# A change to a kernel

A Trainium2 kernel in raw Bass. Each change is traced through the code before it is run; then its result is given, and at the end why.

## The inputs

The reference program's inputs, by name, type and shape:

~~~text
x: float32 [4, 128, 512]
ctx_512: float32 [4, 2048, 256]
L0_xattn_Wq: float32 [512, 512]
L0_xattn_bq: float32 [512]
L0_xattn_Wk: float32 [256, 512]
L0_xattn_bk: float32 [512]
L0_xattn_Wv: float32 [256, 512]
L0_xattn_bv: float32 [512]
L0_attn_D: float32 [512]
L0_attn_Lambda_re: float32 [64]
L0_attn_Lambda_im: float32 [64]
L0_attn_log_dt: float32 [512]
L0_attn_W_re: float32 [512, 64]
L0_attn_W_im: float32 [512, 64]
L0_ffn_w_gate: float32 [512, 8]
L0_ffn_b_gate: float32 [8]
L0_ffn_W1: float32 [8, 512, 2048]
L0_ffn_b1: float32 [8, 2048]
L0_ffn_W2: float32 [8, 2048, 512]
L0_ffn_b2: float32 [8, 512]
~~~

## The kernel

This version passes the check below. Parts that the changes do not touch are left out, as marked.

~~~python
from contextlib import ExitStack
import concourse.bass as bass
from concourse import mybir
F32 = mybir.dt.float32
F32R = mybir.dt.float32r
I32 = mybir.dt.int32
U32 = mybir.dt.uint32
ALU = mybir.AluOpType
ACT = mybir.ActivationFunctionType
AX = mybir.AxisListType.X
P = 128
NB, LQ, D = 4, 128, 512
LK, DC = 2048, 256
NS = 64
NE, DM = 8, 2048
DCH, CCH, MCH = D // P, DC // P, DM // P
KCH = LK // P
NQ = 4
KPQ = KCH // NQ
AH, BL = 16, 8
HG = P // AH
# ... lines 22 to 28 stand in the diff
HN = 1024 // CT
HC = HN // P
EPS = 1e-5
# ... lines 32 to 35 left out
for _name, _n in (("ident", P), ("ones", P), ("cos_f", P), ("sin_f", P), ("cos_t", P), ("sin_t", P),
                  ("pick", P + BL - 1), ("own", HG), ("token", NB), ("earlier", P), ("iota", P), ("blocks", NB), ("rank_e", NE),
                  ("before_e", (NE + 1) * NE)):
# ... lines 39 to 50 stand in the diff
FILLS += [(S_BANK[j], ("s", 0, j)) for j in range(NQ)] + [(T0, ("qb", 1))]
for _b in range(NB - 1):
    for _j in range(NQ):
        FILLS += [((T1, T2)[_j % 2], ("pT", _b, _j)), (S_BANK[_j], ("s", _b + 1, _j))]
    FILLS.append((O_BANK, ("pv", _b)))
    if _b:
        FILLS += [(T0, ("anT", _b - 1)), (T0, ("av", _b - 1))]
FILLS += [(T1, ("pT", 3, 0)), (T2, ("pT", 3, 1)), (T0, ("anT", 2)), (T1, ("pT", 3, 2)), (O_BANK, ("pv", 3)),
          (T2, ("pT", 3, 3)), (T0, ("av", 2)), (T0, ("anT", 3)), (T0, ("av", 3))]
FILLS += [((*S_BANK, T1, T2)[_f % 6], ("k1", _f)) for _f in range(K1)]
FILLS += [(T1, ("uc", 0)), (T2, ("us", 0)), (T0, ("k2",)), (S_BANK[2], ("uc", 1)), (S_BANK[3], ("us", 1)),
# ... lines 62 to 68 stand in the diff
for _bank, _what in FILLS:
    FILL_COUNT[_bank] += 1
    FILL_NO[_what] = (_bank, FILL_COUNT[_bank])
def perceiver_layer(nc, x, ctx, ctx_turned, wq_t, wkb_t, bkq, wv, bv, log_dt, w_ri, lam, d_skip,
                    w_gate, b_gate, w1, b1, w2, b2, times, tables, out):
    sorted_rows = nc.dram_tensor("sorted_rows", ((NB + 1) * P, D + 2), F32, kind="Internal").ap()
    with ExitStack() as stack:
        def sb(name, shape, dt=F32):
            return stack.enter_context(nc.sbuf_tensor(name, shape, dt))
        def sem(name):
            return stack.enter_context(nc.semaphore(name))
        bank = stack.enter_context(nc.psum_tensor("bank", [P, 8, 512], F32))
        def next_at():
            return -(-nc.sbuf_base // 32) * 32
        ring_at = next_at()
# ... lines 84 to 92 stand in the diff
        hbuf = sb("hbuf", [P, 1024])
        late = sb("late", [P, 5 * D])
        kfreq = late[:, 0:2 * D].rearrange("p (k h) -> p k h", k=2)
        wri = late[:, 2 * D:4 * D].rearrange("p (k h) -> p k h", k=2)
        dt_sb = late[:, 4 * D:5 * D]
        xs_t = late[:].rearrange("p (c n) -> p c n", c=DCH)
        small_at = next_at()
        small = sb("small", [P, 1024])
        tab = sb("tab", [P, TABLE_COLS])
        cols = sb("cols", [P, COLS])
        icols = sb("icols", [P, 24], I32)
        def table(name):
            lo, hi = TABLES[name]
            return tab[:, lo:hi]
        ident, ones = table("ident"), table("ones")
# ... lines 108 to 132 left out
        def steps_of(first, last):
            return slice(HG * first, HG * last)
# ... lines 135 to 137 left out
        xn2_t = wri[:, 1, :].rearrange("p (c n) -> p c n", c=DCH)
        wv_sb = hbuf[:].rearrange("p (c n) -> p c n", c=CCH)
        round_v = small[:].rearrange("p (a h) -> p a h", h=D)
        by_group = small[:].rearrange("p (g n) -> p g n", n=2 * HG)
        pad_rows = work[:, 0:D + 2]
        k_time = small[:, 0:D]
# ... lines 144 to 150 stand in the diff
        w_lo = nc.alloc_sbuf_tensor_at("w_lo", [P, 4, 2, 512], F32R, offset=ring_at + 9 * 16384)
        k_hi = w_hi[:].rearrange("p a b n -> p (a b) n")
        k_lo = nc.alloc_sbuf_tensor_at("k_lo", [P, BL, D], F32R, offset=ring_at + 6 * 16384)
# ... lines 154 to 158 left out
        def col(n):
            _next[0] += n
            assert _next[0] <= COLS
            return cols[:, _next[0] - n:_next[0]]
        lam_c, decay, times_c = col(2), col(1), col(AH + BL + 3)
        step_l, phase_c = times_c[:, 0:AH + BL], times_c[:, AH + BL:]
        step_mag, step_ph = col(AH + BL), step_l
        bn6, mv = col(6), col(2 * NB)
        rstd, var_eps, m_half = col(NB), col(NB), col(NB)
        bkq_sb = col(2 * DCH).rearrange("p (e k) -> p e k", k=2)
        bkq_prod, bkq_sum = col(DCH), col(1)
        qbias, wqb, q_bk = col(3), col(DCH), col(NB)
        row_stats, nbias = col(2 * NB * NQ), col(NB)
        qmax, rsum = row_stats[:, 0:NB * NQ], row_stats[:, NB * NQ:]
# ... lines 173 to 180 stand in the diff
            return tab[:, rt0 + i:rt0 + i + n]
        lmax = route(0, 4)
        lsub = route(4, 32).rearrange("p (b e) -> p b e", e=NE)
        first = route(36, 32).rearrange("p (b e) -> p b e", e=NE)
        hot_2d = route(68, 32)
        hot = hot_2d.rearrange("p (b e) -> p b e", e=NE)
        fmax = route(100, 4)
        psum_e = route(104, 4)
        prob = x_ext[:, :, D:D + 1].rearrange("p b o -> p (b o)")
        token = x_ext[:, :, D + 1:D + 2].rearrange("p b o -> p (b o)").bitcast(U32)
        rt1 = TABLES["sin_f"][0]
        lexp = tab[:, rt1:rt1 + 32].rearrange("p (b e) -> p b e", e=NE)
        nwin = tab[:, rt1 + 32:rt1 + 40]
        cum9 = tab[:, rt1 + 40:rt1 + 49]
        slot_e = tab[:, rt1 + 57:rt1 + 89].rearrange("p (b e) -> p b e", e=NE)
        slot = tab[:, rt1 + 89:rt1 + 93]
        rt2 = TABLES["cos_t"][0]
        cum_prod = tab[:, rt2:rt2 + 72].rearrange("p (e f) -> p e f", f=NE)
        slot_k = tab[:, rt2 + 72:rt2 + 88].rearrange("p (b k) -> p b k", b=NB)
        off9 = tab[:, rt2 + 88:rt2 + 97]
        rt3 = TABLES["sin_t"][0]
        seq_before = tab[:, rt3:rt3 + (NB + 1) * NE].rearrange("p (b e) -> p b e", e=NE)
        win_i = icols[:, 0:NE + 1]
        off_i = icols[:, 9:17]
        row_i = icols[:, 17:21].bitcast(U32)
        wg_sb = sb("wg_sb", [P, DCH, NE])
        bg_sb = sb("bg_sb", [P, NE])
        d_sb = kfreq[0:1, 1, :]
        filled = [sem(f"bank{k}_filled") for k in range(8)]
        drained = [sem(f"bank{k}_drained") for k in range(8)]
        place_loaded = [sem(f"place{k}_loaded") for k in range(NSLOT)]
        params_loaded, tab_loaded = sem("params_loaded"), sem("tab_loaded")
        x_loaded = [sem(f"x{b}_loaded") for b in range(NB)]
        bkq_loaded = sem("bkq_loaded")
        wq_loaded = [sem(f"wq{d}_loaded") for d in range(DCH)]
        qk_loaded, wri_loaded = sem("qk_loaded"), sem("wri_loaded")
# ... lines 217 to 223 stand in the diff
        a_mags_ready, b_mags_ready, a_mags_used = sem("a_mags_ready"), sem("b_mags_ready"), sem("a_mags_used")
        coarse_start = sem("coarse_start")
        a_phase_ready, b_phase_ready = sem("a_phase_ready"), sem("b_phase_ready")
# ... lines 227 to 237 left out
        windows_ready, rows_ready = sem("windows_ready"), sem("rows_ready")
        onehot_ready, pad_ready = sem("onehot_ready"), sem("pad_ready")
        xw_ready = sem("xw_ready")
        stages_done = sem("stages_done")
        h_copied = [sem(f"h{s}_copied") for s in range(2)]
        t_filled = [sem(f"t{s}_filled") for s in range(2)]
        h_biased = [sem(f"h{s}_biased") for s in range(2)]
        h_relu = [sem(f"h{s}_relu") for s in range(2)]
# ... lines 246 to 252 stand in the diff
            return ring[:, weight_place(j), :] if weight_place(j) < RING else work[:]
        def weight_count(j):
            return j // NSLOT + (3 if weight_place(j) < NB else 1)
        def after_fill(eng, what):
            b, n = FILL_NO[what]
            eng.wait_ge(filled[b], n)
        def after_read(eng, what):
            b, n = FILL_NO[what]
            eng.wait_ge(drained[b], n)
        def may_fill(eng, what):
            b, n = FILL_NO[what]
            if n > 1:
                eng.wait_ge(drained[b], n - 1)
            return bank[:, b, :]
        def did_fill(ins, what):
            ins.then_inc(filled[FILL_NO[what][0]], 1)
        def may_read(eng, what):
            after_fill(eng, what)
            return bank[:, FILL_NO[what][0], :]
        def did_read(ins, what):
            ins.then_inc(drained[FILL_NO[what][0]], 1)
        def sorted_tokens(eng, c, copy):
            src = may_read(eng, ("xs", c))
            did_read(copy(xs_t[:, c, 0:NB * P], src), ("xs", c))
        def window_row(offset, i):
            return nc.s_assert_within(offset + i * TW, 0, NB * P,
                                      skip_runtime_bounds_check_because="windows cover only the tokens there are")
        def first_layer(e, s):
            return weight_room(UNITS * e + s).rearrange("p (d m) -> p d m", d=DCH)
        def second_layer(e, s):
            return weight_room(UNITS * e + 2 + s).rearrange("p (m n) -> p m n", m=8)
        block = stack.enter_context(nc.Block())
        @block.sync
        def _(sp):
            sp.dma_start(dt_sb, log_dt.partition_broadcast(P)).then_inc(params_loaded, 16)
            sp.dma_start(wk_sb, wkb_t.rearrange("(e p) c -> p e c", p=P)).then_inc(qk_loaded, 16)
            def load_wq(d):
                sp.dma_start(wq_sb[:, :, d * P:(d + 1) * P],
                             wq_t[:, d * P:(d + 1) * P].rearrange("(e p) c -> p e c", p=P)).then_inc(wq_loaded[d], 16)
            def load_x(b):
                sp.dma_start(x_sb[:, b, :], x[b * P:(b + 1) * P, :]).then_inc(x_loaded[b], 16)
# ... lines 294 to 301 left out
            sp.dma_start(tab[:], tables).then_inc(tab_loaded, 16)
            def load_turned(b):
                sp.dma_start(ctx_t[b], ctx_turned[b].rearrange("(c p) n -> p c n", p=P)) \
                    .then_inc(place_loaded[2 * (b % 2)], 16)
            def load_context(b):
                sp.dma_start(ring[:, 2 * (b % 2) + 1, :], ctx[b].rearrange("(p k) c -> p (k c)", p=P)) \
# ... lines 308 to 310 left out
            sp.dma_start(wv_sb, wv.rearrange("(c p) n -> p c n", p=P)).then_inc(wv_loaded, 16)
            load_turned(1)
            load_context(1)
            after_fill(sp, ("bias",))
            sp.dma_start(wri, w_ri.rearrange("k n h -> n k h")).then_inc(wri_loaded, 16)
            sp.dma_start(d_sb, d_skip).then_inc(d_loaded, 16)
            after_fill(sp, ("s", 0, NQ - 1))
            load_turned(2)
            after_fill(sp, ("s", 1, NQ - 1))
            load_turned(3)
            after_fill(sp, ("pv", 0))
            load_context(2)
            after_fill(sp, ("pv", 1))
            load_context(3)
            def load_unit(j):
                e, u = divmod(j, UNITS)
# ... lines 327 to 333 left out
                sp.dma_start(dst, src).then_inc(place_loaded[weight_place(j)], 16)
            for j in range(NSLOT):
# ... lines 336 to 363 stand in the diff
            act.dma_start(times_c, times).then_inc(params_loaded, 16)
            act.dma_start(bkq_sb, bkq.rearrange("(e p) k -> p e k", p=P)).then_inc(bkq_loaded, 16)
            act.dma_start(wg_sb[:], w_gate.rearrange("(c p) e -> p c e", p=P)).then_inc(gate_loaded, 16)
            act.dma_start(bg_sb[:], b_gate.partition_broadcast(P)).then_inc(gate_loaded, 16)
# ... lines 368 to 372 left out
            def turns(first, last):
                for i in range(first, last):
# ... lines 375 to 378 left out
                    ins = act.activation(dst, heads(dt_sb), ACT.Identity, scale=step_ph[:, i:i + 1], bias=shift)
# ... lines 380 to 392 left out
            def weights_copy(d):
                src = may_read(act, ("wqk", d))
                act.activation(wqk[:, d, :], src[:, 0:DC], ACT.Identity)
                did_read(act.activation(wqb[:, d:d + 1], src[:, DC:DC + 1], ACT.Identity), ("wqk", d))
            def turned_rows(b):
                src = may_read(act, ("xnT", b))
                did_read(act.activation(xn1_t[:, :, b * P:(b + 1) * P], src.rearrange("p (c n) -> p c n", c=DCH),
                                        ACT.Identity), ("xnT", b))
# ... lines 401 to 405 left out
            src = may_read(act, ("bias",))
            did_read(act.activation(qbias, src[:, 0:3], ACT.Identity), ("bias",))
            a_sines(0)
            after_read(act, ("bias",))
            src = may_read(act, ("q", 0))
            did_read(act.activation(q_t[:, 0, :], src, ACT.Identity, bias=qbias[:, 0:1]), ("q", 0))
# ... lines 412 to 416 left out
            def softmax_exp(b, j):
                if j == 0:
                    act.wait_ge(rmax_ready, b + 1)
                if b > 0:
                    after_fill(act, ("pT", b - 1, j))
                src = may_read(act, ("s", b, j))
                did_read(act.activation(probs[:, j * 512:(j + 1) * 512], src, ACT.Exp,
                                        bias=nbias[:, b:b + 1], accum_out=rsum[:, NQ * b + j:NQ * b + j + 1]),
                         ("s", b, j))
            def turned_gate_rows(b):
                src = may_read(act, ("x2T", b))
                if b > 0:
                    after_fill(act, ("lg", b - 1))
                did_read(act.activation(xn2_t, src.rearrange("p (c n) -> p c n", c=DCH), ACT.Identity), ("x2T", b))
            def a_magnitudes(first, last):
                act.wait_ge(step_mag_ready, 1)
                for step in range(first, last):
# ... lines 434 to 441 left out
            def b_magnitudes(first, last):
                act.wait_ge(a_mags_used, 3 if first >= 4 else 4)
                for k in range(first, last):
                    if k == 0:
                        act.wait_ge(wri_loaded, 16)
                        act.activation(b_tab[0:NS, 0, :], wri[0:NS, 0, :], ACT.Identity)
                        ins = act.activation(b_tab[NS:P, 0, :], wri[NS:P, 1, :], ACT.Identity, scale=-1.0)
# ... lines 449 to 452 left out
            def turned_probs(b, j):
                src = may_read(act, ("pT", b, j))
                if b > 0:
                    after_fill(act, ("pv", b - 1))
                did_read(act.activation(probs_t[:, KPQ * j:KPQ * j + KPQ, :],
                                        src.rearrange("p (k n) -> p k n", k=KPQ), ACT.Identity),
# ... lines 459 to 504 left out
            act.activation(pick_r[:], table("pick"), ACT.Identity).then_inc(pick_ready, 1)
            after_fill(act, ("pv", 3))
            for q in range(K1 // 2):
                for f in (2 * q, 2 * q + 1):
                    after_read(act, ("k1", f))
                n = D * 2 // K1
                act.activation(k_hi[:, :, n * q:n * (q + 1)], k_parts[:, :, n * q:n * (q + 1)], ACT.Identity) \
                    .then_inc(k_hi_ready, 1)
            src = may_read(act, ("k3", 1))
            did_read(act.activation(kfreq[:, 1, :], src, ACT.Identity), ("k3", 1))
            def rows_high(b):
                act.wait_ge(xn2_ready, b + 1)
                act.activation(xn2_hi[b], xn2[:, b, :], ACT.Identity).then_inc(xn2_hi_ready, 1)
            for b in range(NB):
                turned_gate_rows(b)
                rows_high(b)
            after_fill(act, ("k3", 1))
# ... lines 522 to 551 stand in the diff
                    offset = act.value_load(off_i[0:1, e:e + 1], min_val=0, max_val=NB * P)
                with act.If(bounds[e] < bounds[e + 1]):
                    with act.Fori(bounds[e], bounds[e + 1]) as w:
# ... lines 555 to 565 stand in the diff
            def link(ins):
                steps[0] += 1
                ins.then_inc(dve_step, 1)
# ... lines 569 to 572 left out
            dve.tensor_scalar(step_mag, step_l, decay, -1.0, ALU.mult, ALU.mult).then_inc(step_mag_ready, 1)
            dve.tensor_scalar(step_ph, step_l, lam_c[:, 1:2], 1.0 / TWO_PI, ALU.mult, ALU.mult) \
                .then_inc(step_ph_ready, 1)
            def phases(turns, whole, n, ready):
# ... lines 577 to 579 left out
                link(dve.tensor_scalar(whole, turns, ROUND, ROUND, ALU.add, ALU.subtract))
                dve.tensor_tensor(turns, whole, turns, ALU.subtract).then_inc(ready, 1)
            def a_phases(i):
                first, last = max(2 * i, 1), 2 * i + 2
                phases(a_tab[:, :, steps_of(first, last)], by_group[:, :, steps_of(0, last - first)], i + 1, a_phase_ready)
            def b_phases(i):
                first, last = max(2 * i, 1), 2 * i + 2
                phases(b_sin1[:, first:last, :], round_v[:, 0:last - first, :], AH // 2 + i + 1, b_phase_ready)
            def b_turned(i):
                dve.wait_ge(b_phase_ready, i + 1)
                dve.wait_ge(rows_sent, 32)
                here = b_sin1[:, max(2 * i, 1):2 * i + 2, :]
                dve.scalar_tensor_tensor(out=b_sin2[:, max(2 * i, 1):2 * i + 2, :], in0=here, scalar=-0.25, in1=here,
                                         op0=ALU.is_lt, op1=ALU.add).then_inc(b_turned_ready, 1)
            norms = [0]
            def norm_stats(tiles):
                first = max(norms[0] - 1, 0) % NB
                norms[0] += 1
                for i, t in enumerate(tiles, first):
                    if norms[0] == 1:
                        dve.wait_ge(x_loaded[t], 16)
                    link(dve.bn_stats(bn6, x_sb[:, t, :]))
                    link(dve.bn_aggr(mv[:, 2 * i:2 * i + 2], bn6))
                var = mv.rearrange("p (t k) -> p t k", k=2)[:, first:first + len(tiles), 1:2]
                dve.tensor_scalar(var_eps[:, first:first + len(tiles)].unsqueeze(2), var, EPS, None, ALU.add) \
                    .then_inc(var_ready, 1)
                return norms[0], first
            def normalized(which, tiles, dst, ready):
                number, first = which
                dve.wait_ge(rstd_ready, number)
                for i, t in enumerate(tiles):
                    k = first + i
                    ins = dve.tensor_scalar(dst[i], x_sb[:, t, :], mv[:, 2 * k:2 * k + 1], rstd[:, k:k + 1],
                                            ALU.subtract, ALU.mult)
# ... lines 614 to 617 left out
            link(dve.tensor_tensor(bkq_prod, bkq_sb[:, :, 0], bkq_sb[:, :, 1], ALU.mult))
            dve.tensor_reduce(bkq_sum, bkq_prod, AX, ALU.add).then_inc(bkq_ready, 1)
            a_phases(1)
            normalized(which, range(NB), [xn1[:, b, :] for b in range(NB)], xn1_ready)
            for b in (0, 2):
                src = may_read(dve, ("xnT", b))
                did_read(dve.tensor_copy(xn1_t[:, :, b * P:(b + 1) * P], src.rearrange("p (c n) -> p c n", c=DCH)),
# ... lines 625 to 629 left out
            after_read(dve, ("bias",))
            src = may_read(dve, ("q", 1))
            did_read(dve.tensor_scalar(q_t[:, 1, :], src, qbias[:, 1:2], None, ALU.add), ("q", 1))
# ... lines 633 to 635 left out
            src = may_read(dve, ("qb", 0))
            did_read(dve.tensor_scalar(q_bk[:, 0:1], src[:, 0:1], qbias[:, 2:3], None, ALU.add), ("qb", 0))
            def quarter_max(b, j):
                src = may_read(dve, ("s", b, j))
                return dve.tensor_reduce(qmax[:, NQ * b + j:NQ * b + j + 1], src, AX, ALU.max)
            def row_bias(b):
                link(dve.tensor_reduce(rmax, qmax[:, NQ * b:NQ * b + NQ], AX, ALU.max))
                link(dve.tensor_tensor(rmax_q, rmax, q_bk[:, b:b + 1], ALU.add))
                dve.tensor_tensor(nbias[:, b:b + 1], q_bk[:, b:b + 1], rmax_q, ALU.subtract).then_inc(rmax_ready, 1)
            def a_table(i):
# ... lines 646 to 648 left out
                rows = a_tab[:, :, steps_of(4 * i + first, 4 * i + 4)]
                dve.tensor_tensor(rows, rows, a_mags[i][:, :, steps_of(first, 4)], ALU.mult).then_inc(a_mags_used, 1)
            def fine(i):
                return slice(max(4 * i, 1), 4 * i + 4)
            def b_weighted(i, k):
# ... lines 654 to 656 left out
                return dve.tensor_tensor(sines, sines, wri[:, k, :].unsqueeze(1).to_broadcast([P, sines.shape[1], D]),
                                         ALU.mult)
            def b_sum(i):
                rows = fine(i)
                return dve.tensor_tensor(b_sin1[:, rows, :], b_sin1[:, rows, :], b_sin2[:, rows, :], ALU.add)
            def b_table(i):
                rows = fine(i)
                dve.wait_ge(b_mags_ready, 2 - i)
                dve.tensor_tensor(b_tab[:, rows, :], b_tab[:, rows, :], b_sin1[:, rows, :], ALU.mult) \
                    .then_inc(b_tab_ready, 1)
            def kernel_part(f):
                own = table("own").unsqueeze(1).unsqueeze(1).to_broadcast([P, 4, BL, HG])
                src = may_read(dve, ("k1", f)).rearrange("p (g b two h) -> p g b two h", g=4, b=BL, two=2)
# ... lines 670 to 673 left out
                did_read(dve.tensor_tensor(dst, src[:, :, :, two, :], own, ALU.mult), ("k1", f))
            def part_heads(q):
                n = D * 2 // K1
                return slice(n * q, n * (q + 1))
# ... lines 678 to 682 left out
            def kernel_in_time():
                src = may_read(dve, ("k2",))
# ... lines 685 to 727 left out
                did_read(dve.tensor_tensor(logits[:, b, :], src[:, 0:NE], bg_sb[:], ALU.add), ("lg", b))
# ... lines 729 to 836 left out
            after_read(dve, ("lg", 3))
            link(dve.tensor_reduce(lmax, logits, AX, ALU.max))
            link(dve.tensor_tensor(first, logits, per_e(lmax), ALU.is_equal))
            link(dve.tensor_tensor(first, first, table("rank_e").unsqueeze(1).to_broadcast([P, NB, NE]), ALU.mult))
            link(dve.tensor_reduce(fmax, first, AX, ALU.max))
            dve.tensor_tensor(hot, first, per_e(fmax), ALU.is_equal).then_inc(hot_ready, 1)
            dve.tensor_tensor(lsub, logits, per_e(lmax), ALU.subtract).then_inc(lsub_ready, 1)
            link(dve.memset(seq_before[:, 0, :], 0.0))
            src = may_read(dve, ("route",))
            ranks = src[:, 0:NB * NE].rearrange("p (b e) -> p b e", e=NE)
            seq_counts = src[:, NB * NE:2 * NB * NE].rearrange("p (b e) -> p b e", e=NE)
            for b in range(NB):
                link(dve.tensor_tensor(seq_before[:, b + 1, :], seq_before[:, b, :], seq_counts[:, b, :], ALU.add))
            counts = seq_before[:, NB, :]
            did_read(dve.tensor_tensor(slot_e, seq_before[:, 0:NB, :], ranks, ALU.add), ("route",))
            before = table("before_e").rearrange("p (e f) -> p e f", f=NE)
            link(dve.tensor_tensor(cum_prod, before, counts.unsqueeze(1).to_broadcast([P, NE + 1, NE]), ALU.mult))
            link(dve.tensor_reduce(off9, cum_prod, AX, ALU.add))
            dve.tensor_scalar(nwin, counts, TW / 2 - 0.5, 1.0 / TW, ALU.add, ALU.mult)
            after_read(dve, ("route",))
            link(dve.tensor_tensor(slot_e, slot_e, off9[:, 0:NE].unsqueeze(1).to_broadcast([P, NB, NE]), ALU.add))
            link(dve.tensor_tensor(slot_e, slot_e, hot, ALU.mult))
            link(dve.tensor_reduce(slot, slot_e, AX, ALU.add))
# ... lines 860 to 866 left out
            link(dve.tensor_scalar(nwin, nwin, ROUND, None, ALU.add))
            link(dve.tensor_scalar(nwin, nwin, ROUND, None, ALU.subtract))
            link(dve.tensor_tensor(cum_prod, before, nwin.unsqueeze(1).to_broadcast([P, NE + 1, NE]), ALU.mult))
            link(dve.tensor_reduce(cum9, cum_prod, AX, ALU.add))
            dve.tensor_copy(win_i, cum9).then_inc(windows_ready, 1)
# ... lines 872 to 889 stand in the diff
                bias = b1_sb[:, e, 8 * s:8 * s + 8].rearrange("p (j c) -> p c j", j=CT).unsqueeze(3)
                dve.wait_ge(t_filled[s], w + 1)
                src = bank[:, T_BANK[s], 0:HN].rearrange("p (c j n) -> p c j n", c=HC, j=CT)
# ... lines 893 to 932 stand in the diff
                tiles = slice(0, NB) if k == 1 else slice((k - 2) % NB, (k - 2) % NB + 1)
                pool.wait_ge(var_ready, k)
# ... lines 935 to 939 left out
            for i in range(2):
                rows = slice(i * P // 2, (i + 1) * P // 2)
                pool.dma_start(sorted_rows[NB * P:, :][rows], pad_rows[rows]).then_inc(rows_sent, 16)
# ... lines 943 to 947 left out
            for b in range(NB):
                pool.wait_ge(xn1_ready, b + 1)
                pool.dma_start(x_sb[:, b, :], bv.partition_broadcast(P), accum_op=ALU.add).then_inc(bias_added_to[b], 16)
            for k in range(1, 2 * NB + 1):
                inverse_root(k + 1)
# ... lines 953 to 958 stand in the diff
            pool.wait_ge(windows_ready, 2)
            windows = pool.value_load(win_i[0:1, NE:NE + 1], min_val=0, max_val=MAXW)
            pool.tensor_tensor(rstd, m_half, m_half, ALU.mult).then_inc(send_turn, 1)
            with pool.Fori(0, windows) as w:
                pool.wait_ge(y_summed, CT * w + 3 * CT)
                pool.wait_ge(rows_sent, 16 * w + 32)
                pool.wait_ge(send_turn, w + 1)
                pool.tensor_tensor(rstd, m_half, m_half, ALU.mult).then_inc(send_turn, 1)
                pool.indirect_dma_start(out, bass.IndirectOffsetOnAxis(ap=out_token, axis=0), y_out, None,
                                        bounds_check=NB * LQ - 1, oob_is_err=False).then_inc(rows_sent, 16)
            pool.wait_ge(rows_sent, 16 * windows + 32)
        @block.tensor
        def _(pe):
            def col_slice(c):
# ... lines 973 to 979 stand in the diff
                pe.wait_ge(wq_loaded[d], 16)
                for e in range(DCH):
                    ins = pe.matmul(dst[:, 0:DC + 2], wq_sb[:, e, col_slice(d)], wk_sb[:, e, 0:DC + 2],
                                    start=e == 0, stop=e == DCH - 1)
                did_fill(ins, ("wqk", d))
            pe.wait_ge(tab_loaded, 16)
            for b in range(NB):
                dst = may_fill(pe, ("xnT", b))
                pe.wait_ge(xn1_ready, b + 1)
                for c in range(DCH):
                    ins = pe.transpose(dst[:, col_slice(c)], xn1[:, b, col_slice(c)], ident)
                did_fill(ins, ("xnT", b))
            dst = may_fill(pe, ("bias",))
            pe.wait_ge(bkq_loaded, 16)
            for c in range(CCH):
                for e in range(DCH):
                    pe.matmul(dst[:, c:c + 1], wk_sb[:, e, col_slice(c)], bkq_sb[:, e, 1:2],
                              start=e == 0, stop=e == DCH - 1)
            pe.wait_ge(bkq_ready, 1)
            did_fill(pe.matmul(dst[:, 2:3], ones, bkq_sum, start=True, stop=True), ("bias",))
            for d in range(DCH):
                after_read(pe, ("wqk", d))
            for b in range(NB):
                after_read(pe, ("xnT", b))
            for c in range(CCH):
                dst = may_fill(pe, ("q", c))
                for d in range(DCH):
                    ins = pe.matmul(dst, wqk[:, d, col_slice(c)], xn1_t[:, d, :], start=d == 0, stop=d == DCH - 1)
                did_fill(ins, ("q", c))
            def key_bias(k, batches):
                dst = may_fill(pe, ("qb", k))
                for b in batches:
                    for d in range(DCH):
                        ins = pe.matmul(dst[:, b:b + 1], xn1_t[:, d, col_slice(b)], wqb[:, d:d + 1],
                                        start=d == 0, stop=d == DCH - 1)
                did_fill(ins, ("qb", k))
            key_bias(0, (0,))
            def scores(b, j):
                dst = may_fill(pe, ("s", b, j))
                if j == 0:
                    pe.wait_ge(place_loaded[2 * (b % 2)], 16 * (b // 2 + 1))
                for c in range(CCH):
                    if b == 0 and j == 0:
                        after_read(pe, ("q", c))
                    ins = pe.matmul(dst, q_t[:, c, col_slice(b)], ctx_t[b][:, c, 512 * j:512 * (j + 1)],
                                    start=c == 0, stop=c == CCH - 1)
                did_fill(ins, ("s", b, j))
            def turn_probs(b, j):
                after_read(pe, ("s", b, j))
                dst = may_fill(pe, ("pT", b, j))
                for k in range(KPQ):
                    ins = pe.transpose(dst[:, col_slice(k)], probs[:, col_slice(KPQ * j + k)], ident)
                did_fill(ins, ("pT", b, j))
            def probs_context(b, quarters=range(NQ)):
                for j in quarters:
                    if j == 0:
                        may_fill(pe, ("pv", b))
                        pe.wait_ge(place_loaded[2 * (b % 2) + 1], 16 * (b // 2 + 1))
                    dst = bank[:, O_BANK, 0:DC]
                    after_read(pe, ("pT", b, j))
                    for k in range(KPQ * j, KPQ * j + KPQ):
                        ins = pe.matmul(dst, probs_t[:, k, :], ctx_sb[b][:, k, :], start=k == 0, stop=k == KCH - 1)
                    if j == NQ - 1:
                        did_fill(ins, ("pv", b))
            def kernel_products(f):
                dst = may_fill(pe, ("k1", f))
# ... lines 1046 to 1049 left out
                did_fill(ins, ("k1", f))
            def kernel_in_time():
                dst = may_fill(pe, ("k2",))
                pe.wait_ge(d_loaded, 16)
                pe.matmul(dst, ident[0:1, :], d_sb, start=True, stop=False)
# ... lines 1055 to 1062 left out
                did_fill(ins, ("k2",))
            def kernel_in_frequency():
                after_read(pe, ("k2",))
                for i in range(2):
                    dst = may_fill(pe, ("k3", i))
                    did_fill(pe.matmul(dst, table(("cos_f", "sin_f")[i]), k_time, start=True, stop=True), ("k3", i))
            def turn_values(b):
                dst = may_fill(pe, ("anT", b))
                after_read(pe, ("pv", b))
                for c in range(CCH):
                    ins = pe.transpose(dst[:, col_slice(c)], an[:, col_slice(c)], ident)
                did_fill(ins, ("anT", b))
            def values(b):
                dst = may_fill(pe, ("av", b))
                pe.wait_ge(wv_loaded, 16)
                after_read(pe, ("anT", b))
                for c in range(CCH):
                    ins = pe.matmul(dst, an_t[:, c, :], wv_sb[:, c, :], start=c == 0, stop=c == CCH - 1)
                did_fill(ins, ("av", b))
            def to_frequency(b):
                pe.wait_ge(u_ready, b + 1)
                for what, name in ((("uc", b), "cos_f"), (("us", b), "sin_f")):
                    dst = may_fill(pe, what)
                    did_fill(pe.matmul(dst, table(name), u_sb[:, b, :], start=True, stop=True), what)
            def to_time(b):
                after_read(pe, ("uc", b))
                after_read(pe, ("us", b))
                dst = may_fill(pe, ("y", b))
# ... lines 1091 to 1094 left out
                did_fill(pe.matmul(dst, table("sin_t"), sin2, start=False, stop=True), ("y", b))
            def turn_gate_rows(b):
                pe.wait_ge(xn2_ready, b + 1)
                dst = may_fill(pe, ("x2T", b))
                for c in range(DCH):
                    ins = pe.transpose(dst[:, col_slice(c)], xn2[:, b, col_slice(c)], ident)
                did_fill(ins, ("x2T", b))
            def gate(b):
                dst = may_fill(pe, ("lg", b))
                pe.wait_ge(gate_loaded, 32)
                after_read(pe, ("x2T", b))
                for c in range(DCH):
                    ins = pe.matmul(dst[:, 0:NE], xn2_t[:, c, :], wg_sb[:, c, :], start=c == 0, stop=c == DCH - 1)
                did_fill(ins, ("lg", b))
# ... lines 1109 to 1155 left out
            after_read(pe, ("lg", 1))
            keep_warm(2, tab[:, 0:2 * P])
            turn_gate_rows(3)
            gate(3)
            dst = may_fill(pe, ("route",))
            pe.wait_ge(hot_ready, 1)
# ... lines 1162 to 1168 stand in the diff
                    pe.wait_ge(onehot_ready, b + 1)
                    pe.wait_ge(xn2_lo_ready, b + 1)
                    pe.matmul(dst, xn2_hi[b][:, col_slice(c)], onehot[:, b, :], start=b == 0, stop=False)
                    ins = pe.matmul(dst, xn2_lo[b][:, col_slice(c)], onehot[:, b, :], start=False, stop=b == NB - 1)
                if b == NB - 1:
                    did_fill(ins, ("xs", c))
# ... lines 1175 to 1177 left out
            def hidden(e, w, s, chunks):
                unit = UNITS * e + s
                for d in chunks:
# ... lines 1181 to 1184 left out
                    for j in range(CT):
                        ins = pe.matmul(bank[j * TW:(j + 1) * TW, H_BANK[s], 0:HN], xw[:, d, :],
                                        first_layer(e, s)[:, d, j * HN:(j + 1) * HN], start=d == 0, stop=d == DCH - 1)
                if d == DCH - 1:
# ... lines 1189 to 1196 stand in the diff
                for c in chunks:
                    if c == 0:
                        pe.wait_ge(place_loaded[weight_place(unit)], 16 * weight_count(unit))
                        pe.wait_ge(h_relu[s], w + 1)
                        if s == 0:
                            pe.wait_ge(y_summed, CT * w + CT + 1)
                            pe.wait_ge(y_part_ready, (CT - 1) * w + CT - 1)
                    for j in range(CT):
                        ins = pe.matmul(bank[j * TW:(j + 1) * TW, Y_BANK, :], h_t[s][:, c, j, :],
                                        second_layer(e, s)[:, HC * j + c, :],
                                        start=s == 0 and c == 0, stop=s == 1 and c == HC - 1)
                if c == HC - 1:
# ... lines 1209 to 1215 stand in the diff
                    with pe.Fori(bounds[e], bounds[e + 1]) as w:
                        hidden(e, w, 0, (0, 1, 2, 3))
                        hidden(e, w, 1, (0, 1))
# ... lines 1219 to 1224 left out
def shape_tables():
# ... lines 1226 to 1232 left out
    put("ident", np.eye(P))
# ... lines 1234 to 1253 left out
def kernel(**inputs):
# ... lines 1255 to 1261 left out
    arrays = {
# ... lines 1263 to 1279 left out
        "b2": g["L0_ffn_b2"],
# ... lines 1281 to 1284 left out
    args = [nc.dram_tensor(k, v.shape, mybir.dt.from_np(v.dtype), kind="ExternalInput").ap()
# ... lines 1286 to 1290 left out
~~~

## The check

Each version is built for the chip and then run in the instruction-level simulator with its race detector on. The run must end, and the outputs must be finite and agree with the reference within bounds. A version can fail by a data race, a semaphore race, a deadlock, NaN or inf, wrong values, a read of memory that it has not written, or a refusal by the build. The simulator fills memory that was never written with NaN and refuses most reads of bytes that still belong to an earlier tile.

## Change 1, to the kernel above

~~~diff
--- before.py
+++ after.py
@@ -22,7 +22,6 @@
 CT = 4
 TW = P // CT
 MAXW = NE + (NB * LQ - NE) // TW
-NB2 = 2
 RING = 10
 NSLOT = RING + 1
 UNITS = 4
@@ -39,12 +38,12 @@
     TABLES[_name] = (_at, _at + _n)
     _at += _n
 TABLE_COLS = _at
-COLS = 152
+COLS = 149
 K1 = 16
 WK = DC + 4
 S_BANK = [0, 1, 2, 3]
 T0, T1, T2, O_BANK = 4, 5, 6, 7
-H_BANK, T_BANK, Y_BANK = (4, 5), (6, 7), 0
+H_BANK, T_BANK, Y_BANK, PART_BANK = (1, 2), (3, 4), 0, (5, 6, 7)
 FILLS = [(S_BANK[d], ("wqk", d)) for d in range(DCH)]
 FILLS += [((T0, T1, T2, O_BANK)[b], ("xnT", b)) for b in range(NB)] + [(S_BANK[3], ("bias",))]
 FILLS += [(S_BANK[c], ("q", c)) for c in range(CCH)] + [(O_BANK, ("qb", 0))]
@@ -62,7 +61,8 @@
           (S_BANK[0], ("k3", 0)), (S_BANK[1], ("k3", 1)), (O_BANK, ("uc", 2)), (T0, ("us", 2)), (S_BANK[0], ("y", 0)),
           (T1, ("uc", 3)), (T2, ("us", 3)), (S_BANK[1], ("y", 1)), (S_BANK[2], ("x2T", 0)), (S_BANK[3], ("y", 2)),
           (S_BANK[2], ("lg", 0)), (O_BANK, ("x2T", 1)), (T0, ("y", 3)), (O_BANK, ("lg", 1)), (T1, ("x2T", 2)),
-          (T1, ("lg", 2)), (T2, ("x2T", 3)), (T2, ("lg", 3)), (S_BANK[0], ("route",))]
+          (T1, ("lg", 2)), (T2, ("x2T", 3)), (T2, ("lg", 3)), (S_BANK[0], ("route",)), (T0, ("hotT",)),
+          *(((T1, T2, O_BANK, T0)[b], ("b2", b)) for b in range(NB))]
 FILLS += [(S_BANK[c], ("xs", c)) for c in range(DCH)]
 FILL_NO = {}
 FILL_COUNT = [0] * 8
@@ -84,9 +84,6 @@
         ring = sb("ring", [P, RING, 4096])
         x_ext = sb("x_ext", [P, NB, D + 2])
         x_sb = x_ext[:, :, 0:D]
-        x_rows_w = x_ext[0:TW, 0, :]
-        y_part = [x_ext[0:TW, k, 0:D] for k in (1, 2)]
-        y_sum = x_ext[0:TW, 3, 0:D]
         work_at = next_at()
         work = sb("work", [P, 4096])
         hbuf_at = next_at()
@@ -144,7 +141,9 @@
         b1_sb = small[:, 0:NE * MCH].rearrange("p (e c) -> p e c", e=NE)
         xw = small[:, NE * MCH:NE * MCH + DCH * TW].rearrange("p (c n) -> p c n", c=DCH)
         y_out = small[0:TW, 512:1024]
-        b2_sb = [tab[0:TW, P + i * D:P + (i + 1) * D] for i in range(NB2)]
+        x_rows_w = tab[0:TW, P:P + D + 2]
+        y_sum = x_rows_w[:, 0:D]
+        b2_sb, hot_t = wri[:, 0, :], kfreq[:, 0, 0:P]
         hid = [hbuf[:, i * HN:(i + 1) * HN] for i in range(2)]
         h_t = [hbuf[:, (2 + i) * HN:(3 + i) * HN].rearrange("p (c j n) -> p c j n", c=HC, j=CT) for i in range(2)]
         w_hi = nc.alloc_sbuf_tensor_at("w_hi", [P, 4, 2, 512], F32R, offset=ring_at + 8 * 16384)
@@ -173,8 +172,7 @@
         rmax, rmax_q, rtot = col(1), col(1), col(1)
         quarter = col(1)
         spare = row_stats
-        row_cols = col(3)[0:TW]
-        row_prob, row_token, out_token = row_cols[:, 0:1], row_cols[:, 1:2].bitcast(U32), row_cols[:, 2:3].bitcast(U32)
+        out_token = col(1)[0:TW].bitcast(U32)
         logits = tab[:, TABLES["pick"][0]:TABLES["pick"][0] + NB * NE].rearrange("p (b e) -> p b e", e=NE)
         rt0 = TABLES["cos_f"][0]
         def route(i, n):
@@ -217,7 +215,7 @@
         bias_added_to = [sem(f"bias_added_to{b}") for b in range(NB)]
         wv_loaded, gate_loaded, d_loaded = sem("wv_loaded"), sem("gate_loaded"), sem("d_loaded")
         bias_loaded = sem("bias_loaded")
-        b2_loaded = [sem(f"b2_{i}_loaded") for i in range(NB2)]
+        b2_loaded = sem("b2_loaded")
         dve_step = sem("dve_step")
         dt_ready, step_mag_ready, step_ph_ready = sem("dt_ready"), sem("step_mag_ready"), sem("step_ph_ready")
         half_ready, zeros_ready = sem("half_ready"), sem("zeros_ready")
@@ -246,7 +244,7 @@
         y_part_ready, y_summed = sem("y_part_ready"), sem("y_summed")
         send_turn, rows_sent = sem("send_turn"), sem("rows_sent")
         sorted_sent, prob_ready = sem("sorted_sent"), sem("prob_ready")
-        x_rows_loaded, x_rows_used = sem("x_rows_loaded"), sem("x_rows_used")
+        x_rows_loaded = sem("x_rows_loaded")
         def weight_place(j):
             return (0, 2, 1, 3, 4, 5, 7, 6, 8, 9, 10)[j % NSLOT]
         def weight_room(j):
@@ -336,28 +334,17 @@
                 after_fill(sp, (("s", 2, NQ - 1), ("s", 3, NQ - 1), ("pv", 2), ("pv", 3), ("k1", K1 - 1), ("k1", K1 - 1),
                                 ("k1", K1 - 1), ("k2",), ("xs", DCH - 1), ("xs", DCH - 1),
                                 ("xs", DCH - 1))[j])
+                if j == NB:
+                    for b in range(NB):
+                        sp.dma_start(b2_sb[b * TW:b * TW + NE, :], b2).then_inc(b2_loaded, 16)
                 load_unit(j)
             sp.wait_ge(windows_ready, 1)
-            sp.wait_ge(rows_ready, 2)
-            sp.wait_ge(prob_ready, 1)
             last = [sp.value_load(win_i[0:1, e + 1:e + 2], min_val=0, max_val=MAXW) for e in range(NE)]
-            def load_b2(e):
-                sp.dma_start(b2_sb[e % NB2], b2[e].partition_broadcast(TW)).then_inc(b2_loaded[e % NB2], 16)
-            def next_b2(e):
-                sp.wait_ge(x_rows_used, last[e] + 1)
-                sp.wait_ge(b2_loaded[e % NB2], 16 * (e // NB2 + 1))
-                load_b2(e + NB2)
-            for e in range(NB2):
-                load_b2(e)
             for j in range(NSLOT, NE * UNITS):
                 e, u = divmod(j - NSLOT, UNITS)
-                if u == 0 and e > 0:
-                    next_b2(e - 1)
                 sp.wait_ge(stages_done, UNITS * last[e] + u + 1)
                 sp.wait_ge(place_loaded[weight_place(j)], 16 * (weight_count(j) - 1))
                 load_unit(j)
-            for e in range((NE * UNITS - 1 - NSLOT) // UNITS, NE - NB2):
-                next_b2(e)
         @block.scalar
         def _(act):
             act.dma_start(lam_c, lam).then_inc(params_loaded, 16)
@@ -522,30 +509,32 @@
             act.dma_start(b1_sb, b1).then_inc(bias_loaded, 16)
             act.wait_ge(lsub_ready, 1)
             act.activation(lexp, lsub, ACT.Exp).then_inc(lexp_ready, 1)
+            src = may_read(act, ("hotT",))
+            did_read(act.activation(hot_t, src[:, 0:P], ACT.Identity), ("hotT",))
             act.wait_ge(windows_ready, 2)
             bounds = [act.value_load(win_i[0:1, e:e + 1], min_val=0, max_val=MAXW) for e in range(2)]
             offset = act.value_load(off_i[0:1, 0:1], min_val=0, max_val=NB * P)
             for c in range(0, DCH, 2):
                 sorted_tokens(act, c, lambda dst, src: act.activation(dst, src, ACT.Identity))
             def load_rows(first_row, w):
-                act.wait_ge(x_rows_used, w + 1)
+                act.wait_ge(y_summed, CT * w + 2 * CT)
                 act.wait_ge(sorted_sent, 16 * NB)
+                act.wait_ge(rows_sent, 32)
                 act.dma_start(x_rows_w, sorted_rows[bass.ds(first_row, TW), :]).then_inc(x_rows_loaded, 16)
-            def outputs_moved(w):
+            def output_moved(w, k):
                 act.wait_ge(stages_done, UNITS * w + UNITS)
-                act.wait_ge(sorted_sent, 16 * NB)
-                for k in range(1, CT):
-                    act.wait_ge(y_summed, CT * w + (CT, CT - 1, CT + 2)[k - 1])
-                    act.activation(y_part[(k - 1) % 2], bank[k * TW:(k + 1) * TW, Y_BANK, :], ACT.Identity) \
-                        .then_inc(y_part_ready, 1)
+                act.wait_ge(y_summed, CT * w + k + 1)
+                act.activation(bank[0:TW, PART_BANK[k - 1], :], bank[k * TW:(k + 1) * TW, Y_BANK, :], ACT.Identity) \
+                    .then_inc(y_part_ready, 1)
             def hidden_copied(w, s):
                 act.wait_ge(stages_done, UNITS * w + UNITS + 1 + s)
                 act.activation(hid[s], bank[:, H_BANK[s], 0:HN], ACT.Identity).then_inc(h_copied[s], 1)
             act.wait_ge(bias_loaded, 16)
-            act.wait_ge(rows_sent, 32)
             for c in range(DCH):
                 after_read(act, ("xs", c))
             act.wait_ge(pad_ready, 1)
+            for b in range(NB):
+                after_read(act, ("b2", b))
             for e in range(NE):
                 if e > 0:
                     bounds.append(act.value_load(win_i[0:1, e + 1:e + 2], min_val=0, max_val=MAXW))
@@ -555,11 +544,14 @@
                         first_row = window_row(offset, w - bounds[e])
                         act.wait_ge(stages_done, UNITS * w + 2)
                         act.activation(xw, xs_t[:, :, bass.ds(first_row, TW)], ACT.Identity).then_inc(xw_ready, 1)
-                        outputs_moved(w)
+                        output_moved(w, 1)
+                        output_moved(w, 2)
+                        hidden_copied(w, 0)
+                        output_moved(w, 3)
+                        hidden_copied(w, 1)
                         load_rows(first_row, w)
-                        hidden_copied(w, 0)
-                        hidden_copied(w, 1)
-            outputs_moved(bounds[NE])
+            for k in range(1, CT):
+                output_moved(bounds[NE], k)
         @block.vector
         def _(dve):
             steps = [0]
@@ -872,18 +864,23 @@
             dve.tensor_copy(off_i, off9[:, 0:NE]).then_inc(windows_ready, 1)
             dve.tensor_copy(row_i, slot).then_inc(rows_ready, 1)
             dve.tensor_copy(token, table("token")).then_inc(rows_ready, 1)
-            dve.memset(row_cols, 0.0).then_inc(x_rows_used, 1)
-            one_ahead = UNITS * [stages_done] + CT * [y_summed]
+            one_ahead = UNITS * [stages_done] + CT * [y_summed] + [x_rows_loaded]
             for i, s in enumerate(one_ahead):
                 dve.memset(spare[:, i:i + 1], 0.0).then_inc(s, 1)
             dve.wait_ge(lexp_ready, 1)
             link(dve.tensor_reduce(psum_e, lexp, AX, ALU.add))
             dve.reciprocal(prob, psum_e).then_inc(prob_ready, 1)
-            dve.memset(xs_t[:, :, NB * P:], 0.0).then_inc(pad_ready, 1)
+            after_fill(dve, ("b2", NB - 1))
+            dve.memset(xs_t[:, :, NB * P:NB * P + TW], 0.0).then_inc(pad_ready, 1)
             dve.wait_ge(windows_ready, 2)
             bounds = [dve.value_load(win_i[0:1, e:e + 1], min_val=0, max_val=MAXW) for e in range(2)]
             for c in range(1, DCH, 2):
                 sorted_tokens(dve, c, dve.tensor_copy)
+            dve.wait_ge(prob_ready, 1)
+            for b in range(NB):
+                src = may_read(dve, ("b2", b))
+                did_read(dve.scalar_tensor_tensor(out=x_sb[:, b, :], in0=src, scalar=x_ext[:, b, D:D + 1], in1=x_sb[:, b, :],
+                                                  op0=ALU.mult, op1=ALU.add), ("b2", b))
             dve.wait_ge(bias_loaded, 16)
             after_read(dve, ("xs", 0))
             def hidden_relu(e, w, s):
@@ -893,40 +890,32 @@
                 dve.tensor_tensor(h_t[s], src, bias.to_broadcast([P, HC, CT, TW]), ALU.add).then_inc(h_biased[s], 1)
                 dve.wait_ge(h_biased[s], w + 1)
                 dve.tensor_scalar(h_t[s], h_t[s], 0.0, None, ALU.max).then_inc(h_relu[s], 1)
-            def outputs_summed(w):
-                dve.wait_ge(rows_sent, 16 * w + 16)
-                dve.tensor_copy(out_token, row_token)
-                for k in range(CT):
-                    dve.wait_ge(y_summed, CT * w + CT + k)
-                    if k == 0:
-                        dve.wait_ge(sorted_sent, 16 * NB)
-                        dve.wait_ge(stages_done, UNITS * w + UNITS)
-                        src = bank[0:TW, Y_BANK, :]
-                    else:
-                        dve.wait_ge(y_part_ready, (CT - 1) * w + k)
-                        src = y_part[(k - 1) % 2]
-                    dve.scalar_tensor_tensor(out=y_out if k == CT - 1 else y_sum, in0=src, scalar=row_prob, in1=y_sum,
-                                             op0=ALU.mult, op1=ALU.add).then_inc(y_summed, 1)
-            def rows_biased(e, w):
-                dve.wait_ge(y_summed, CT * w + 2 * CT)
-                dve.wait_ge(x_rows_loaded, 16 * w + 16)
-                dve.wait_ge(b2_loaded[e % NB2], 16 * (e // NB2 + 1))
-                dve.tensor_copy(row_prob, x_rows_w[:, D:D + 1])
-                dve.tensor_copy(row_token, x_rows_w[:, D + 1:D + 2].bitcast(U32))
-                dve.scalar_tensor_tensor(out=y_sum, in0=b2_sb[e % NB2], scalar=x_rows_w[:, D:D + 1],
-                                         in1=x_rows_w[:, 0:D], op0=ALU.mult, op1=ALU.add).then_inc(x_rows_used, 1)
+            def output_summed(w, k):
+                dve.wait_ge(y_summed, CT * w + CT + k)
+                if k == 0:
+                    dve.wait_ge(x_rows_loaded, 16 * w + 1)
+                    dve.wait_ge(rows_sent, 16 * w + 16)
+                    dve.tensor_copy(out_token, x_rows_w[:, D + 1:D + 2].bitcast(U32))
+                    dve.wait_ge(stages_done, UNITS * w + UNITS)
+                    src = bank[0:TW, Y_BANK, :]
+                else:
+                    dve.wait_ge(y_part_ready, (CT - 1) * w + k)
+                    src = bank[0:TW, PART_BANK[k - 1], :]
+                dve.scalar_tensor_tensor(out=y_out if k == CT - 1 else y_sum, in0=src, scalar=x_rows_w[:, D:D + 1],
+                                         in1=y_sum, op0=ALU.mult, op1=ALU.add).then_inc(y_summed, 1)
             for e in range(NE):
                 if e > 0:
                     bounds.append(dve.value_load(win_i[0:1, e + 1:e + 2], min_val=0, max_val=MAXW))
                 with dve.If(bounds[e] < bounds[e + 1]):
                     with dve.Fori(bounds[e], bounds[e + 1]) as w:
-                        dve.wait_ge(x_rows_used, w + 1)
-                        outputs_summed(w)
+                        output_summed(w, 0)
+                        output_summed(w, 1)
                         hidden_relu(e, w, 0)
+                        output_summed(w, 2)
+                        output_summed(w, 3)
                         hidden_relu(e, w, 1)
-                        rows_biased(e, w)
-            dve.wait_ge(x_rows_used, bounds[NE] + 1)
-            outputs_summed(bounds[NE])
+            for k in range(CT):
+                output_summed(bounds[NE], k)
         @block.gpsimd
         def _(pool):
             def inverse_root(k):
@@ -953,6 +942,7 @@
             pool.wait_ge(rows_ready, 2)
             pool.wait_ge(prob_ready, 1)
             for b in range(NB):
+                after_read(pool, ("b2", b))
                 pool.indirect_dma_start(sorted_rows, bass.IndirectOffsetOnAxis(ap=row_i[:, b:b + 1], axis=0),
                                         x_ext[:, b, :], None).then_inc(sorted_sent, 16)
             pool.wait_ge(sorted_sent, 16 * NB)
@@ -973,7 +963,7 @@
                 return slice(c * P, (c + 1) * P)
             def keep_warm(n, row):
                 for _ in range(n):
-                    pe.matmul(bank[:, O_BANK, 0:row.shape[1]], row[:, 0:P], row, start=True, stop=True)
+                    pe.matmul(bank[:, S_BANK[1], 0:row.shape[1]], row[:, 0:P], row, start=True, stop=True)
             pe.wait_ge(qk_loaded, 16)
             for d in range(DCH):
                 dst = may_fill(pe, ("wqk", d))
@@ -1162,7 +1152,18 @@
             pe.matmul(dst[:, 0:NB * NE], table("earlier"), hot_2d, start=True, stop=True)
             ins = pe.matmul(dst[:, NB * NE:2 * NB * NE], ones, hot_2d, start=True, stop=True)
             did_fill(ins, ("route",))
-            keep_warm(4, tab[:, 0:2 * P])
+            dst = may_fill(pe, ("hotT",))
+            for b in range(NB):
+                ins = pe.matmul(dst[b * TW:b * TW + NE, 0:P], hot[:, b, :], ident, start=True, stop=True)
+            did_fill(ins, ("hotT",))
+            keep_warm(1, tab[:, 0:2 * P])
+            pe.wait_ge(b2_loaded, 16 * NB)
+            after_read(pe, ("hotT",))
+            for b in range(NB):
+                dst = may_fill(pe, ("b2", b))
+                rows = slice(b * TW, b * TW + NE)
+                did_fill(pe.matmul(dst, hot_t[rows, :], b2_sb[rows, :], start=True, stop=True), ("b2", b))
+            keep_warm(2, tab[:, 0:2 * P])
             def sorting(c, batches):
                 for b in batches:
                     dst = may_fill(pe, ("xs", c)) if b == 0 else bank[:, S_BANK[c], :]
@@ -1189,8 +1190,12 @@
                     ins.then_inc(stages_done, 1)
             def turn_hidden(w, s):
                 pe.wait_ge(h_copied[s], w + 1)
+                if s == 1:
+                    pe.wait_ge(drained[T_BANK[s]], FILL_COUNT[T_BANK[s]])
                 for c in range(HC):
-                    ins = pe.transpose(bank[:, T_BANK[s], col_slice(c)], hid[s][:, col_slice(c)], ident)
+                    for j in range(CT):
+                        ins = pe.matmul(bank[j * TW:(j + 1) * TW, T_BANK[s], col_slice(c)],
+                                        hid[s][:, c * P + j * TW:c * P + (j + 1) * TW], ident, start=True, stop=True)
                 ins.then_inc(t_filled[s], 1)
             def output(e, w, s, chunks):
                 unit = UNITS * e + 2 + s
@@ -1209,7 +1214,7 @@
                     ins.then_inc(stages_done, 1)
             pe.wait_ge(windows_ready, 2)
             bounds = [pe.value_load(win_i[0:1, e:e + 1], min_val=0, max_val=MAXW) for e in range(NE + 1)]
-            for b in range(8):
+            for b in (Y_BANK, *H_BANK, T_BANK[0]):
                 pe.wait_ge(drained[b], FILL_COUNT[b])
             for e in range(NE):
                 with pe.If(bounds[e] < bounds[e + 1]):
~~~

### Trace

1. Hunks in order.
 - Constants: `NB2` dropped, `COLS` 152 to 149, hidden banks (1,2), turn banks (3,4), Y 0, new `PART_BANK` 5, 6, 7.
 - `FILLS`: `hotT` on bank 4, `b2` 0..3 on banks 5, 6, 7, 4.
 - Buffers: `x_rows_w` = `tab[0:32, 128:642]`, `y_sum` inside it; `b2_sb` = `wri[:,0,:]`; `hot_t` = `kfreq[:,0,0:128]`; `out_token` one column.
 - Semaphores: one `b2_loaded`; `x_rows_used` gone.
 - SP: four small b2 loads at j=4; per-expert b2 loads gone.
 - ACT: copies `hotT`, moves Y slices into PSUM, interleaves them with hidden copies.
 - DVE: `x_rows_loaded` gets one increment ahead, pad memset narrowed, b2 added to `x_sb`, sums split.
 - Pool: waits for b2 reads.
 - PE: `keep_warm` on bank 1, hotT and b2 matmuls, turn by 32-column matmuls, fewer drain waits.

2. `COLS`: does the assert in `col` fire? The calls: 2+1+27=30, `step_mag` 24 gives 54, `bn6` and `mv` 14 give 68, three of 4 give 80, `bkq_sb` 8 gives 88, 4+1 gives 93, 3+4+4 gives 104, `row_stats` 32 and `nbias` 4 give 140, `rmax`, `rmax_q` and `rtot` 143, `quarter` 144, `out_token` 145. 145 is below 149. The starting value of `_next` is in lines left out.

3. `hotT`. Each `matmul(dst[b*TW:b*TW+NE, 0:P], hot[:, b, :], ident...)` has K=128, M=8, N=128, at output partitions 0, 32, 64, 96. ACT copies all 128 partitions, though rows 8..31 of each quadrant are not written here. Are they NaN? Bank 4 earlier held `("y", 3)`, written over 128 partitions and 512 columns, so the rows are stale and finite; a start flag clears bits, not data (the Trainium skill's PSUM page). Only the eight valid rows are used later. The copy overwrites `kfreq`, last used for y 3, which precedes xn2 3, the logits and `hot_ready`.

4. b2 loads. SP issues them at j=4 after `("k1", K1 - 1)` is filled; `wri[:,0,:]` was read by `b_weighted` and by ACT for `b_tab`, both needed by k1. `wri[:,1,:]` (`xn2_t`) is disjoint. Four loads add 64 and PE waits `16 * NB` = 64. Matmul b takes K=8 at partitions 32b, output [128,512] in its own bank, so no two row tiles share a bank; starts 0/32/64/96 are the legal ones in the Trainium skill's TensorE page. Bank 4 is taken twice: `may_fill` of `("b2",3)` waits for the hotT drain.

5. `late` overlaps. `xs_t` rows are 640 wide: c=0 covers `hot_t`, c=1 and c=2 cover parts of `b2_sb` (columns 1024..1536). Copies wait for the xs fills, which PE issues after the b2 matmuls; matmuls complete in order. The pad memset at c=1 hits 1152..1184, inside `b2_sb`, and waits `after_fill(dve, ("b2", NB - 1))`. At c=2 it hits `xn2_t`, read before `("lg",3)`. A window starts at most at row 512 and reads 32 rows, to 544: exactly the narrowed pad.

6. b2 added to x. `scalar_tensor_tensor` has one PSUM input, a per-partition SBUF scalar (prob) and `x_sb`. DVE waits `prob_ready` for its own reciprocal. Pool waits `after_read(pool, ("b2", b))` before scattering `x_ext`. The value is x + prob*b2[expert], what `rows_biased` computed for each real token; rows a window borrows from the next expert were already overwritten by a later send.

7. Deadlock before the loop? ACT drains hotT after lexp; PE then fills b2 0..3; DVE waits for b2 3, then copies xs 1 and 3, then drains b2. PE fills xs without needing those b2 drains, since xs is on banks 0..3. ACT waits for all xs and b2 drains, which need nothing later of ACT. It closes. The maker of `onehot` is left out; its reads of `slot` precede the xs fills.

8. `keep_warm` on bank 1: does it strike a live fill? The last one before xs 1 is `("y", 1)`. The printed call follows `after_read(pe, ("lg", 1))`, and lg 1 depends on xn2 of batch 1, hence on y 1 having been read. Lines 1109 to 1155 are left out and may hold other calls.

9. First trip, w=0. `x_rows_w` has not been loaded. Tab column 640 (the scalar) and 641 (token) are `seq_before[:,0,0:2]`, set to 0.0. `y_sum` lies on ones, cos_f, sin_f, cos_t and routing scratch, all written and finite. Bank 0 holds xs 0, drained. Results go to `y_out` but are not sent: Pool's first send waits `CT * w + 3 * CT` = 12, which is 4 ahead, 4 for w=0 and 4 for w=1. Readers of the overwritten tab (keep_warm, route, hotT) run on PE before xs 3, which DVE has waited for. The identity at columns 0..127 stays intact.

10. `x_rows_loaded`. The memset adds 1; load w adds 16. `wait_ge(x_rows_loaded, 16 * w + 1)`: 1 at w=0, 17 at w=1, 16W+1 at the end, each the full sum. Load w is issued after `y_summed` reaches 4w+8, so only one is in flight and no partial value meets the wait. The DMA page advises one dedicated semaphore, zero at first use, waits at multiples of 16; here it starts at 1. The arithmetic still needs all 16 increments, and the memset is ordered before the first load through `y_summed` 8. The Trainium skill does not say the build refuses it.

11. Window loop. ACT: xw, move 1, move 2, hidden 0, move 3, hidden 1, load. Move k waits `CT * w + k + 1`: 4w+2 is sum (w-1,1), 4w+3 is (w-1,2), 4w+4 is (w-1,3), so each part bank has been read before its rewrite. DVE sum k waits `y_part_ready` 3w+k. PE's output waits `y_summed` 4w+5 and `y_part_ready` 3w+3, so Y is not overwritten early. Relu 0 needs `turn_hidden(w,0)`, which needs hidden copy 0, earlier on ACT; sums 2 and 3 need moves 2 and 3, which need only w-1 sums and stages. ACT's load needs sum 3. No cycle. `out_token` and `y_out` wait rows_sent `16 * w + 16`, the send of window w-2.

12. Bank conflicts: ACT reads Y at quadrants 1..3 while DVE reads quadrant 0, allowed for different quadrants. ACT writes part bank k-1, DVE reads it after `y_part_ready`. Banks 5..7 are released by ACT's b2 `after_read` waits; bank 4 by PE's wait at s=1; banks 0..3 by PE's loop wait.

13. Turn: `hid[s][:, c*P+j*TW : ...]` as a 32-column stationary operand against ident gives 32 rows at 32j and 128 columns, the same as rows 32j.. of the old transpose. Nothing accumulates, so the start flags are harmless.

14. No fault was found in printed lines. The riskiest new access is `y_sum` and the scalar on `tab` at w=0; it closes with `link(dve.memset(seq_before[:, 0, :], 0.0))` and the xs waits. Residual risk lies in hidden keep_warm calls and the mixed increments of `x_rows_loaded`. The forecast is a pass.

Verdict before the run: it passes the check (chance of passing: 73 in 100).

### Result

The version passed the check. It also gave the right result on a Trainium2 chip.

## Why change 1 passed

A near version failed with a data race:

~~~text
RaceCondition: Single-core race (core 0)
WRITE(late) without proper synchronization with prior op READ(late) which is PE instruction #390, but this WRITE is only synchronized with PE instructions through #384.
Prior Instruction I-3005 :  PE Matmult wait:S[bank5_drained]>=15 out=[dt.float32@bank_set+2560:[[4096, 128], [1, 512]]] in=[dt.float32@late_set+1024:[[2560, 8], [1, 512]], dt.float32@late_set:[[2560, 8], [1, 128]]] start_tensor_calc=True stop_tensor_calc=True tile_size=(32, 128) tile_position=(0, 0)  update:S[bank5_filled]++1
Current Instruction I-1700 : DVE Memset out=[dt.float32@late_set+512:[[2560, 128], [640, 4], [1, 128]]] mode=Const constant=0  update:S[pad_ready]++1
~~~

From that version to this one:

~~~diff
--- before.py
+++ after.py
@@ -871,5 +871,6 @@
             link(dve.tensor_reduce(psum_e, lexp, AX, ALU.add))
             dve.reciprocal(prob, psum_e).then_inc(prob_ready, 1)
-            dve.memset(xs_t[:, :, NB * P:], 0.0).then_inc(pad_ready, 1)
+            after_fill(dve, ("b2", NB - 1))
+            dve.memset(xs_t[:, :, NB * P:NB * P + TW], 0.0).then_inc(pad_ready, 1)
             dve.wait_ge(windows_ready, 2)
             bounds = [dve.value_load(win_i[0:1, e:e + 1], min_val=0, max_val=MAXW) for e in range(2)]
~~~

The place most likely to break is the pad memset on `xs_t`. `xs_t` and `b2_sb` share `late`: `b2_sb` is `wri[:, 0, :]`, columns 1024 to 1535, and the full-width pad covers 512 to 639, 1152 to 1279, 1792 to 1919 and 2432 to 2559. The second stretch lies inside `b2_sb`.

The near version's message names this pair. PE instruction #390 reads `late_set+1024` over 512 columns. Its `bank5_filled` increment and tile position (0, 0) fit b2 product 0. The DVE memset was ordered after PE only through #384.

`after_fill(dve, ("b2", NB - 1))` orders the memset behind the last b2 product. The Trainium skill's TensorE page says matmuls complete in program order, so one wait covers all four.

Narrowing to `TW` does not remove the overlap: 1152 to 1183 is still in `b2_sb`. The wait does the work. A window reads rows below 544 only, so the smaller pad suffices.

The kernel before the change needed no such wait: its `b2_sb` lay in `tab`.

The rule, that a write must be ordered after another engine's read of the same bytes, comes from the message. No chip run of the near version is shown.

The trace in hindsight. Step 5 decided it: it places `xs_t` over `b2_sb`, puts the c=1 pad at 1152 to 1184, and closes it with `after_fill(dve, ("b2", NB - 1))`. Step 14 ranked `y_sum` on `tab` as riskier; the near version's failure was at step 5's place.

The pass settles for this build step 10's doubt over `x_rows_loaded`, which starts at 1 rather than 0: waits of 1, 17 and 16W+1 still need every full load. It also settles step 8's hidden `keep_warm` calls.

Steps 2 (start of `_next`), 3 (use of `kfreq`), 7 (maker of `onehot`), 8 and 11 (rest of PE's loop order) rested partly on left-out lines.

To carry over. When a change moves an operand into a buffer that a later tensor overlays, compute the column ranges of every write to the overlay, padding memsets included, and find for each the wait on the operand's last reader.
